# A change to a kernel

A Trainium2 kernel in raw Bass. Each change is traced through the code before it is run; then its result is given, and at the end why.

## The inputs

From the reference program:

~~~python
kernel_name = 'mk_decoder_preln_d4_seqx_r8_7ec63b'
~~~

The reference program's inputs, by name, type and shape:

~~~text
x: float32 [1, 1024, 128]
ctx_1024: float32 [1, 6404, 128]
mask_BxS2_bf1: bool [1, 6404]
mask_Bx1x1xS2_ik0: int32 [1, 1, 1, 6404]
L0_attn_W_Q: float32 [128, 128]
L0_attn_W_K: float32 [128, 128]
L0_attn_W_V: float32 [128, 128]
L0_attn_W_O: float32 [128, 128]
L0_xattn_Wq: float32 [128, 1024]
L0_xattn_bq: float32 [1024]
L0_xattn_Wk: float32 [128, 1024]
L0_xattn_bk: float32 [1024]
L0_xattn_Wv: float32 [128, 1024]
L0_xattn_bv: float32 [1024]
L0_xattn_Wo: float32 [1024, 128]
L0_xattn_bo: float32 [128]
L0_ffn_w1_w: float32 [512, 128]
L0_ffn_w1_s: float32 [512]
L0_ffn_w2_w: float32 [512, 128]
L0_ffn_w2_s: float32 [512]
L0_ffn_h1_w: float32 [512, 512]
L0_ffn_h1_s: float32 [512]
L0_ffn_h2_w: float32 [512, 512]
L0_ffn_h2_s: float32 [512]
L0_ffn_w3_w: float32 [128, 512]
L0_ffn_w3_s: float32 [128]
L1_attn_Wq: float32 [128, 1024]
L1_attn_bq: float32 [1024]
L1_attn_Wk: float32 [128, 1024]
L1_attn_bk: float32 [1024]
L1_attn_Wv: float32 [128, 1024]
L1_attn_bv: float32 [1024]
L1_attn_Wo: float32 [1024, 128]
L1_attn_bo: float32 [128]
L1_xattn_Wq: float32 [128, 128]
L1_xattn_Wkv: float32 [128, 256]
L1_ffn_W1: float32 [512, 128]
L1_ffn_b1: float32 [512]
L1_ffn_W2: float32 [128, 512]
L1_ffn_b2: float32 [128]
L2_attn_W_in: float32 [192, 128]
L2_attn_W_gate: float32 [192, 128]
L2_attn_conv_w: float32 [192, 1, 4]
L2_attn_conv_b: float32 [192]
L2_attn_W_out: float32 [128, 192]
L2_attn_rg_in_w: float32 [192, 192]
L2_attn_rg_in_b: float32 [192]
L2_attn_rg_gate_w: float32 [192, 192]
L2_attn_rg_gate_b: float32 [192]
L2_attn_forget_lambda: float32 [192]
L2_attn_mlp_gate_w: float32 [192, 128]
L2_attn_mlp_up_w: float32 [192, 128]
L2_attn_mlp_down_w: float32 [128, 192]
L2_attn_norm1_w: float32 [128]
L2_attn_norm2_w: float32 [128]
L2_xattn_Wq: float32 [128, 128]
L2_xattn_Wk: float32 [128, 128]
L2_xattn_Wv: float32 [128, 128]
L2_xattn_Wo: float32 [128, 128]
L2_ffn_sim_matrix: float32 [128, 16]
L2_ffn_gates: float32 [16]
L2_ffn_q_proj: float32 [16, 128, 128]
L2_ffn_k_proj: float32 [16, 128, 128]
L2_ffn_v_proj: float32 [16, 128, 128]
L2_ffn_o_proj: float32 [16, 128, 128]
L3_attn_W_Q: float32 [8, 16, 16]
L3_attn_W_K: float32 [8, 16, 16]
L3_attn_W_V: float32 [8, 16, 16]
L3_attn_W_G: float32 [128, 128]
L3_attn_W_O: float32 [128, 128]
L3_attn_gn_weight: float32 [128]
L3_attn_gn_bias: float32 [128]
L3_xattn_Wq: float32 [128, 128]
L3_xattn_bq: float32 [128]
L3_xattn_Wk: float32 [128, 128]
L3_xattn_bk: float32 [128]
L3_xattn_Wv: float32 [128, 128]
L3_xattn_bv: float32 [128]
L3_xattn_Wo: float32 [128, 128]
L3_xattn_bo: float32 [128]
L3_ffn_gate: float32 [128, 8]
L3_ffn_experts_w1: float32 [8, 128, 512]
L3_ffn_experts_w2: float32 [8, 512, 128]
L3_ffn_experts_w3: float32 [8, 128, 512]
~~~

## The kernel

This version passes the check below. Parts that the changes do not touch are left out, as marked.

~~~python
from contextlib import ExitStack
import math
import numpy as np
import concourse.bass as bass
from concourse import mybir
F32 = mybir.dt.float32
BF16 = mybir.dt.bfloat16
I32 = mybir.dt.int32
U32 = mybir.dt.uint32
ALU = mybir.AluOpType
ACT = mybir.ActivationFunctionType
AX = mybir.AxisListType.X
D = 128
S = 1024
HALF = 512
TOK_TILES = S // 128
CHUNK = 512
TPC = CHUNK // 128
# ... lines 19 to 21 left out
HALVES = [slice(h * HALF, (h + 1) * HALF) for h in range(S // HALF)]
# ... lines 23 to 25 left out
    def up(self):
        self.n += 1
        return self.sem, 1
# ... lines 29 to 31 left out
    def at(self, k):
        assert k > 0
        return self.sem, self.base + k
# ... lines 35 to 41 left out
        self.nc, self.ctx, self.semaphores, self.idle, self.tiles = nc, ctx, {}, [], 0
        self.ps = ctx.enter_context(nc.psum_tensor("ps", [128, 8, HALF], F32))
# ... lines 44 to 55 left out
    def tile(self, stack, name, shape, dt=F32):
        self.tiles += 1
        return stack.enter_context(self.nc.sbuf_tensor(f"{name}_{self.tiles}", list(shape), dt))
    def load(self, stack, arrived, name, src, shape=None, dt=F32):
# ... lines 60 to 67 left out
    nc, ps, C = k.nc, k.ps, k.consts
# ... lines 69 to 107 left out
def ffn_ternary_gated(k, io, X, stack):
    nc, ps = k.nc, k.ps
    F = io["L0_ffn_w1_w"].shape[1]
    T = F // 128
    arrived, gate_mm, gated, up_mm, upped, one_mm, first, two_mm, second, down_mm, x_added = k(
# ... lines 113 to 124 left out
        for half, sl in enumerate(HALVES):
# ... lines 126 to 136 left out
        for half, sl in enumerate(HALVES):
# ... lines 138 to 142 left out
        for half, sl in enumerate(HALVES):
# ... lines 144 to 148 left out
        for half, sl in enumerate(HALVES):
# ... lines 150 to 154 left out
        for half, sl in enumerate(HALVES):
# ... lines 156 to 158 left out
        for half, sl in enumerate(HALVES):
# ... lines 160 to 162 left out
        for half, sl in enumerate(HALVES):
# ... lines 164 to 167 left out
        for half, sl in enumerate(HALVES):
# ... lines 169 to 172 left out
        for half, sl in enumerate(HALVES):
# ... lines 174 to 179 left out
    nc, ps = k.nc, k.ps
# ... lines 181 to 204 left out
def ffn_ternary_gelu(k, io, X, stack):
    nc, ps = k.nc, k.ps
    F = io["L1_ffn_W1"].shape[1]
    T = F // 128
# ... lines 209 to 218 left out
    first = ternary(k, arrived.all(), w1[:], work[:, 0, :], s[:, 0, :], 4, "w1")
# ... lines 220 to 223 left out
        for half, sl in enumerate(HALVES):
# ... lines 225 to 227 left out
        for half, sl in enumerate(HALVES):
# ... lines 229 to 233 left out
        for half, sl in enumerate(HALVES):
# ... lines 235 to 238 left out
        for half, sl in enumerate(HALVES):
# ... lines 240 to 244 left out
def recurrent_block(k, io, X, stack):
    nc, ps = k.nc, k.ps
    R, T = io["L2_attn_W_in"].shape[1] // 2, 2
    K = io["L2_attn_conv_w"].shape[-1]
# ... lines 249 to 283 left out
        for half, sl in enumerate(HALVES):
# ... lines 285 to 287 left out
        for half, sl in enumerate(HALVES):
# ... lines 289 to 291 left out
        for half, sl in enumerate(HALVES):
# ... lines 293 to 298 left out
        for half, sl in enumerate(HALVES):
# ... lines 300 to 304 left out
        for half, sl in enumerate(HALVES):
# ... lines 306 to 308 left out
        for half, sl in enumerate(HALVES):
# ... lines 310 to 312 left out
        for half, sl in enumerate(HALVES):
# ... lines 314 to 316 left out
        for half, sl in enumerate(HALVES):
# ... lines 318 to 354 left out
        for half, sl in enumerate(HALVES):
# ... lines 356 to 359 left out
        for half, sl in enumerate(HALVES):
# ... lines 361 to 367 left out
        for half, sl in enumerate(HALVES):
# ... lines 369 to 371 left out
        for half, sl in enumerate(HALVES):
            for m in range(T):
                nc.tensor.matmul(ps[0:R, 2 * half + m, :], lhsT=m_up[:, m * R:(m + 1) * R], rhs=h[:, sl], start=True, stop=True).then_inc(*up_mm.up())
        for half, sl in enumerate(HALVES):
# ... lines 376 to 380 left out
        for half, sl in enumerate(HALVES):
# ... lines 382 to 385 left out
        for half, sl in enumerate(HALVES):
# ... lines 387 to 390 left out
        for half, sl in enumerate(HALVES):
            nc.vector.wait_ge(*down_mm.at(half + 1))
            nc.vector.tensor_tensor(x[:, sl], x[:, sl], ps[:, 4 + 2 * half, :], ALU.add).then_inc(*x_down.up())
        for half, sl in enumerate(HALVES):
# ... lines 395 to 400 left out
    nc, ps = k.nc, k.ps
# ... lines 402 to 424 left out
    nc, ps = k.nc, k.ps
# ... lines 426 to 445 left out
    nc, ps = k.nc, k.ps
    E, F = io["L3_ffn_experts_w1"].shape[0], io["L3_ffn_experts_w1"].shape[2]
    T = F // 128
    (gate_in, expert_in0, expert_in1, numbered, zeroed, logits_mm, logits_set, topped, step, exped, chosen, gate_mm, gated, up_mm, upped,
     down_mm, weighed, x_added) = k("weights", "expert_in0", "expert_in1", "numbered", "zeroed", "logits_mm", "logits_set", "topped", "step",
# ... lines 451 to 566 left out
        for half, sl in enumerate(HALVES):
# ... lines 568 to 572 left out
def output_projection(k, O, weight, parts, X, stack, after, weights_in, bias=None):
    nc, ps = k.nc, k.ps
# ... lines 575 to 609 left out
    nc, ps = k.nc, k.ps
# ... lines 611 to 633 left out
    nc, ps = k.nc, k.ps
# ... lines 635 to 638 left out
        for half, sl in enumerate(HALVES):
            nc.tensor.matmul(ps[:, bank + half, :], lhsT=w[:], rhs=h[:, sl], start=True, stop=True).then_inc(*plain_mm.up())
        for half, sl in enumerate(HALVES):
            nc.tensor.matmul(ps[:, bank + 2 + half, :], lhsT=w_turned[:], rhs=h[:, sl], start=True, stop=True).then_inc(*turned_mm.up())
    def dve():
        for half, sl in enumerate(HALVES):
            nc.vector.wait_ge(*plain_mm.at(half + 1))
            nc.vector.tensor_tensor(a[:, sl], ps[:, bank + half, :], cos[:, sl], ALU.mult).then_inc(*rotating.up())
        for half, sl in enumerate(HALVES):
            nc.vector.wait_ge(*turned_mm.at(half + 1))
            nc.vector.tensor_tensor(b[:, sl], ps[:, bank + 2 + half, :], sin[:, sl], ALU.mult).then_inc(*rotating.up())
        for half, sl in enumerate(HALVES):
# ... lines 651 to 658 left out
STEPS = [(half, j) for half in range(2) for j in range(4 * half + 4)]
def causal_products(k, heads, Q, K, V, dv, O, cos_heads=None, heads_in=None):
    nc, ps = k.nc, k.ps
# ... lines 662 to 664 left out
    with ExitStack() as stack:
        A = k.tile(stack, "A", [128, 4, HALF])
# ... lines 667 to 683 left out
        def products(head, n):
            half, kt = STEPS[n]
            g, slot, s = 12 * head + n, n % 4, head % 2
            if 4 <= n < 8:
                nc.tensor.wait_ge(*beside.at(4 * head + n - 3))
            else:
                nc.tensor.wait_ge(*diagonal.at(8 * head + (n if n < 4 else n - 4) + 1))
            for j in range(4):
                if half * 4 + j >= kt:
                    mm = nc.tensor.matmul(ps[:, 4 + 2 * s + half, j * dv:(j + 1) * dv], lhsT=A[:, slot, j * 128:(j + 1) * 128],
                                          rhs=V[:, kt, head, :], start=False, stop=True, skip_group_check=True)
            mm.then_inc(*product_mm.up())
# ... lines 696 to 780 left out
def cosformer(k, io, X, stack):
    nc, ps = k.nc, k.ps
    H = 16
# ... lines 784 to 791 left out
    V = k.tile(stack, "V", [128, TOK_TILES, H, d + 1])
    O = k.tile(stack, "O", [128, TOK_TILES, H * d])
# ... lines 794 to 809 left out
    with ExitStack() as inner:
        bqk = k.tile(inner, "bqk", [128, 2, 2])
        den = k.tile(inner, "den", [128, 4, 4])
        Q, K = (k.tile(inner, n, [128, 2, S]) for n in ("Q", "K"))
# ... lines 814 to 816 left out
def retention(k, io, X, stack):
    nc, ps = k.nc, k.ps
    H = D // 16
# ... lines 820 to 826 left out
    V = k.tile(stack, "V", [128, TOK_TILES, H, d])
    O = k.tile(stack, "O", [128, TOK_TILES, D])
    normed = layer_norm(k, X, h, tmp)
    values = values_by_token(k, h, w["W_V"], H, d, V, [arrived.all(), normed[0], normed[1]])
    scratch = nc.dram_tensor("retention_heads", (2, D, S), F32, kind="Internal").ap()
# ... lines 832 to 834 left out
    with ExitStack() as inner:
        Q, K = (k.tile(inner, n, [128, 2, S]) for n in ("Q", "K"))
# ... lines 837 to 839 left out
        causal_products(k, H, Q, K, V, d, O, heads_in=scratch)
    G = TOK_TILES * H
# ... lines 842 to 867 left out
        for half, sl in enumerate(HALVES):
            nc.tensor.matmul(ps[:, 2 + half, :], lhsT=w["W_G"][:], rhs=h[:, sl], start=True, stop=True).then_inc(*swish_mm.up())
        for half, sl in enumerate(HALVES):
# ... lines 871 to 873 left out
        for half, sl in enumerate(HALVES):
# ... lines 875 to 877 left out
        for half, sl in enumerate(HALVES):
# ... lines 879 to 883 left out
        for half, sl in enumerate(HALVES):
# ... lines 885 to 889 left out
def softmax_heads(k, Q, K, values, dv, O, heads, causal, heads_in, stack):
    nc, ps = k.nc, k.ps
    scored, shaded, maxed, exp_done, inverse, turned, act_turned, dve_turned, multiplied, out_done, head_in = k(
        "scored", "shaded", "maxed", "exp_done", "inverse", "turned", "act_turned", "dve_turned", "multiplied", "out_done", "head_in")
    N, room = heads * TOK_TILES, Q.shape[1]
# ... lines 895 to 908 left out
        for head in range(heads if heads_in else 0):
# ... lines 910 to 953 left out
    def act():
        for n in range(N + 2):
            if n < N:
                width = tiles_of(n) * 128
                scores = ps[:, 2 * (n % 2):2 * (n % 2) + 2, :].rearrange("p a b -> p (a b)")[:, 0:width]
# ... lines 959 to 964 left out
    def dve():
        for n in range(N + 3):
            if n < N:
                width = tiles_of(n) * 128
                scores = ps[:, 2 * (n % 2):2 * (n % 2) + 2, :].rearrange("p a b -> p (a b)")[:, 0:width]
# ... lines 970 to 991 left out
def causal_attention(k, io, X, stack):
    nc, ps = k.nc, k.ps
    H = 16
# ... lines 995 to 999 left out
    V = k.tile(stack, "V", [128, TOK_TILES, H, d])
    O = k.tile(stack, "O", [128, TOK_TILES, D])
    room = 4
    Q, K = (k.tile(stack, n, [128, room, S]) for n in ("Q", "K"))
# ... lines 1004 to 1007 left out
    scratch = nc.dram_tensor("rope_heads", (2, D, S), F32, kind="Internal").ap()
# ... lines 1009 to 1012 left out
    done = softmax_heads(k, Q, K, lambda head, j: V[:, j, head, :], d, O, H, True, scratch, stack)
    k.barrier()
    output_projection(k, O, lambda f: w["W_O"][:], 1, X, stack, done, arrived.all())
def attention_of_experts(k, io, X, stack):
    nc, ps = k.nc, k.ps
# ... lines 1018 to 1030 left out
    Q, K, Vt = (k.tile(stack, n, [128, 1, S]) for n in ("Q", "K", "Vt"))
    V = k.tile(stack, "V", [128, TOK_TILES, D])
    O = k.tile(stack, "O", [128, TOK_TILES, D])
# ... lines 1034 to 1144 left out
        for half in range(2):
# ... lines 1146 to 1159 left out
        for half in range(2):
# ... lines 1161 to 1174 left out
    done = softmax_heads(k, Q, K, lambda head, j: V[:, j, :], D, O, 1, False, None, stack)
# ... lines 1176 to 1191 left out
        for half, sl in enumerate(HALVES):
# ... lines 1193 to 1211 left out
        self.Q = dram("Q", (heads, self.rows, S), self.dt)
        self.V = dram("V", (self.chunks, heads, 128, TPC * self.dv), F32)
# ... lines 1214 to 1266 left out
    nc, ps = k.nc, k.ps
    H, d, dv = A.H, A.d, A.dv
    F = H * d
    T, width = F // 128, min(HALF, F)
# ... lines 1271 to 1392 left out
    nc, ps = k.nc, k.ps
# ... lines 1394 to 1400 left out
        T = A.H * A.d // 128
# ... lines 1402 to 1449 left out
def cross_heads(k, A, stack):
    nc, ps = k.nc, k.ps
    H, d, dv, rows, dt, G, C = A.H, A.d, A.dv, A.rows, A.dt, A.groups, A.chunks
# ... lines 1453 to 1459 left out
    units = [(g, start) for g in range(TPC // G) for start in range(0, S, piece)]
# ... lines 1461 to 1464 left out
     negated, rows_mm, rows_set, sums_mm, sums_out, sums_stored, out_copied, out_stored, zeroed) = k(
# ... lines 1466 to 1472 left out
    Pr = k.tile(stack, "Pr", [128, 2 * TPC, S])
    Oc = k.tile(stack, "Oc", [128, S])
    if own_sum:
        Ps, Dc = k.tile(stack, "Ps", [128, S]), k.tile(stack, "Dc", [1, S])
    if softmax:
        Kn, Qn = k.tile(stack, "Kn", [128, 2, CHUNK], BF16), k.tile(stack, "Qn", [128, S], BF16)
        mx, red = k.tile(stack, "mx", [128, TOK_TILES]), k.tile(stack, "red", [128, 2, TOK_TILES])
# ... lines 1480 to 1556 left out
    def pe():
        def scores(j, t, z, zn):
            T = TPC * j + t
            b = T % 2
            if T >= 2:
                nc.tensor.wait_ge(*exp_done.at(T - 1))
            for half, sl in enumerate(HALVES):
                mm = nc.tensor.matmul(ps[:, 2 * b + half, :], lhsT=Kc[:, z, t * 128:(t + 1) * 128], rhs=Qc[:, sl], start=True, stop=not wide)
                if wide:
                    mm = nc.tensor.matmul(ps[:, 2 * b + half, :], lhsT=Ka[:, zn, t * 128:(t + 1) * 128], rhs=Qa[:, sl], start=False, stop=True)
            mm.then_inc(*scored.up())
        def maxima(i, q, z):
            M = 8 * i + q
            if M >= 2:
                nc.tensor.wait_ge(*reduced.at(M - 1))
            mm = nc.tensor.matmul(ps[:, 4 + q % 2, :], lhsT=Qn[:, q * 128:(q + 1) * 128], rhs=Kn[:, z, :], start=True, stop=not wide)
            if wide:
                mm = nc.tensor.matmul(ps[:, 4 + q % 2, :], lhsT=Qa0[:, q * 128:(q + 1) * 128], rhs=Ka[:, z, :], start=False, stop=True)
            mm.then_inc(*maxima_mm.up())
# ... lines 1576 to 1736 left out
    nc, ps = k.nc, k.ps
    H, d, G = A.H, A.d, A.groups
    T, per_tile, width = H * d // 128, 128 // d, 128 // G
# ... lines 1740 to 1798 left out
        for half, sl in enumerate(HALVES):
# ... lines 1800 to 1806 left out
        for half, sl in enumerate(HALVES):
# ... lines 1808 to 1817 left out
    A = Cross(k.nc, io, name, heads, d, split, softmax, masked)
# ... lines 1819 to 1825 left out
class Context:
# ... lines 1827 to 1833 left out
        self.t = k.tile(stack, "ctx", [128, self.padded])
# ... lines 1835 to 1839 left out
    def keys_in(self, c):
        return min(CHUNK, self.n_keys - CHUNK * c)
def masked_context(k, io, ctx, mask, stack):
    nc, ps = k.nc, k.ps
# ... lines 1844 to 1912 left out
def cross_0(k, io, X, stack):
    nc, ps, ctx = k.nc, k.ps, k.context
    P, C, KT, d = 8, ctx.chunks, ctx.tiles, 64
    N, LAG = P * C, C + 1
    scale = 1.0 / math.sqrt(d)
    (weights, zeroed, constant_mm, constant_set, reduced, key_mm, value_mm, query_mm, maxima_mm, rows_mm, sums_mm, out_mm, key_set, key_copied, value_set,
     query_set, query_copied, merged, rows_step, rows_set, sums_set, scored, exp_done, weighed, acc_copied, summed0, summed1, inverse_step, x_added) = k(
# ... lines 1920 to 1929 left out
    Q, Qb = k.tile(stack, "Q", [128, 3, S]), k.tile(stack, "Qb", [128, 2, S], BF16)
    Qa, ones = k.tile(stack, "Qa", [128, 2, S], BF16), k.tile(stack, "ones", [128, 128], BF16)
    Pr = k.tile(stack, "Pr", [128, 4, 2, 2, HALF])
    Ps0, Ps1 = k.tile(stack, "Ps0", [128, 2, 2, HALF]), k.tile(stack, "Ps1", [128, 2, 2, HALF])
    Ur, over = k.tile(stack, "Ur", [128, S]), k.tile(stack, "over", [128, S])
    mx, red, neg = k.tile(stack, "mx", [128, 8, 2]), k.tile(stack, "red", [128, 2, 8, 2]), k.tile(stack, "neg", [128, 8, 2])
    mz = k.tile(stack, "mz", [128, 8, 2, 64], BF16)
    ones_f, zero_row = k.tile(stack, "ones_f", [128, 64]), k.tile(stack, "zero_row", [1, HALF], BF16)
    out_bias = k.tile(stack, "out_bias", [128, 1])
    head = lambda a: slice(64 * a, 64 * a + 64)
# ... lines 1940 to 1953 left out
    def pe():
        taken = {0: [], 2: [], 4: []}
        def take_banks(b, *when_free):
            for mark in taken[b]:
                nc.tensor.wait_ge(*mark)
            taken[b] = when_free
        def maxima(i, q):
            b = maxima_bank(i, q)
            take_banks(b, reduced.at(8 * i + q + 1))
            if q == 0:
                nc.tensor.wait_ge(*key_copied.at(i + 1))
                nc.tensor.wait_ge(*query_copied.at(i // C + 1))
            n = ctx.keys_in(i % C)
            for a in range(2):
                mm = nc.tensor.matmul(ps[:, b + a, 0:n], lhsT=Qb[head(a), i // C % 2, q * 128:(q + 1) * 128], rhs=Kb[head(a), i % 2, 0:n], start=True, stop=True)
            mm.then_inc(*maxima_mm.up())
        def scores(j, s, half):
            t, p = KT * (j // C) + TPC * (j % C) + s, j // C
            if s == 0 and half == 0:
                nc.tensor.wait_ge(*key_set.at(j + 1))
                if j % C == 0:
                    nc.tensor.wait_ge(*query_set.at(p + 1))
                    nc.tensor.wait_ge(*rows_set.at(p + 1))
            take_banks(2 * half, exp_done.at(2 * t + half + 1))
            sl = HALVES[half]
            for a in range(2):
                nc.tensor.matmul(ps[:, 2 * half + a, :], lhsT=Kr[head(a), j % 16, s * 128:(s + 1) * 128], rhs=Q[head(a), p % 3, sl], start=True, stop=False)
            for a in range(2):
                mm = nc.tensor.matmul(ps[:, 2 * half + a, :], lhsT=ones[head(a), :], rhs=Qa[head(a), p % 2, sl], start=False, stop=True)
            mm.then_inc(*scored.up())
        def products(t):
            p, kt = t // KT, t % KT
            j = p * C + kt // TPC
            if kt == 0:
                if p:
                    nc.tensor.wait_ge(*acc_copied.at(p))
                for half in range(2):
                    nc.tensor.matmul(ps[:, 6 + half, :], lhsT=zero_row[:, 0:128], rhs=zero_row[:], start=True, stop=True, skip_group_check=True)
            if kt % TPC == 0:
                nc.tensor.wait_ge(*value_set.at(j + 1))
            for half in range(2):
                nc.tensor.wait_ge(*exp_done.at(2 * t + half + 1))
                for a in range(2):
                    at = (kt % TPC) * 128 + 64 * a
                    mm = nc.tensor.matmul(ps[head(a), 6 + half, :], lhsT=Vc[:, j % 3, at:at + 64], rhs=Pr[:, t % 4, half, a, :], start=False, stop=True, skip_group_check=True)
            mm.then_inc(*weighed.up())
# ... lines 2000 to 2022 left out
        def sums(p):
            take_banks(4, sums_set.at(p + 1))
            nc.tensor.wait_ge(*summed0.at(KT * (p + 1)))
            nc.tensor.wait_ge(*summed1.at(KT * (p + 1)))
# ... lines 2027 to 2043 left out
        for g, j, steps in turns():
            for s in range(steps):
                t = KT * (j // C) + TPC * (j % C) + s
                items = maxima_at(g, s, steps)
# ... lines 2048 to 2066 left out
    def act():
        def exponential(j, s, half):
            t = KT * (j // C) + TPC * (j % C) + s
            nc.scalar.wait_ge(*scored.at(2 * t + half + 1))
            if t >= 4:
                nc.scalar.wait_ge(*weighed.at(t - 3))
# ... lines 2073 to 2076 left out
            kt = t % KT
            nc.scalar.activation(Pr[:, t % 4, half].rearrange("p a n -> p (a n)"), ps[:, 2 * half:2 * half + 2, :].rearrange("p a n -> p (a n)"), ACT.Exp,
                                 bias=key_bias[:, kt:kt + 1]).then_inc(*exp_done.up())
        pair = ps[:, 4:6, :].rearrange("p a n -> p (a n)")
        for g, j, steps in turns():
            for s in range(steps):
# ... lines 2083 to 2086 left out
                if p is not None:
                    nc.scalar.wait_ge(*weighed.at(KT * (p + 1)))
                    if p:
                        nc.scalar.wait_ge(*out_mm.at(p))
                    nc.scalar.copy(Ur[:], ps[:, 6:8, :].rearrange("p a n -> p (a n)")).then_inc(*acc_copied.up())
                if s == 0 and g + 1 < N:
                    i = g + 1
                    nc.scalar.wait_ge(*key_mm.at(i + 1))
                    if i >= 16:
                        nc.scalar.wait_ge(*scored.at(2 * (KT * ((i - 16) // C) + min(KT, TPC * ((i - 16) % C + 1)))))
                    nc.scalar.activation(Kr[:, i % 16, :], ps[:, 4, :], ACT.Identity, bias=bk[:, i // C:i // C + 1]).then_inc(*key_set.up())
                    if i >= 2:
                        nc.scalar.wait_ge(*maxima_mm.at(8 * (i - 1)))
                    nc.scalar.activation(Kb[:, i % 2, :], ps[:, 4, :], ACT.Identity, bias=bk[:, i // C:i // C + 1]).then_inc(*key_copied.up())
                if s == 0 and 0 <= j + 1 < N:
                    n = 128 * ctx.tiles_in((j + 1) % C)
                    nc.scalar.wait_ge(*value_mm.at(j + 2))
                    if j + 1 >= 3:
                        nc.scalar.wait_ge(*weighed.at(KT * ((j - 2) // C) + min(KT, TPC * ((j - 2) % C + 1))))
                    nc.scalar.copy(Vc[:, (j + 1) % 3, 0:n], ps[:, 5, 0:n]).then_inc(*value_set.up())
                p = pair_for(g, s, C, 1)
                if p is not None:
                    nc.scalar.wait_ge(*rows_mm.at(p + 1))
                    if p >= 2:
                        nc.scalar.wait_ge(*scored.at(2 * KT * (p - 1)))
                    nc.scalar.copy(Qa[:, p % 2, :], pair).then_inc(*rows_set.up())
                p = pair_for(g, s, LAG + C, 1)
                if p is not None:
# ... lines 2115 to 2117 left out
                    nc.scalar.copy(over[:], pair).then_inc(*sums_set.up())
    def dve():
        nc.vector.memset(ones[:], 1.0)
        nc.vector.memset(ones_f[:], 1.0)
        nc.vector.memset(zero_row[:], 0.0).then_inc(*zeroed.up())
# ... lines 2123 to 2130 left out
        for g, j, steps in turns():
            for s in range(steps):
                for q in maxima_at(g, s, steps):
                    nc.vector.wait_ge(*maxima_mm.at(8 * g + q + 1))
                    if g >= 2 and q == 0:
                        nc.vector.wait_ge(*merged.at(g - 1))
                    nc.vector.tensor_reduce(red[:, g % 2, q, :], ps[:, maxima_bank(g, q):maxima_bank(g, q) + 2, 0:ctx.keys_in(g % C)], AX, ALU.max).then_inc(*reduced.up())
                p = pair_for(g, s, -1, 1)
                if p is not None:
                    nc.vector.wait_ge(*query_mm.at(p + 1))
                    if p >= 3:
                        nc.vector.wait_ge(*scored.at(2 * KT * (p - 2)))
# ... lines 2143 to 2148 left out
                p = pair_for(g, s, LAG + C + 2, 1)
# ... lines 2150 to 2153 left out
                p = pair_for(g, s, LAG + C + 2, 2)
# ... lines 2155 to 2162 left out
            if 0 <= g < N:
                nc.vector.wait_ge(*reduced.at(8 * (g + 1)))
                if g % C == 0:
                    nc.vector.tensor_copy(mx[:], red[:, g % 2]).then_inc(*merged.up())
                else:
                    nc.vector.wait_ge(*merged.at(g))
                    nc.vector.tensor_tensor(mx[:], mx[:], red[:, g % 2], ALU.max).then_inc(*merged.up())
# ... lines 2170 to 2179 left out
    def pool():
        for g, j, steps in turns():
            for s in range(steps):
                if 0 <= j < N:
                    t = KT * (j // C) + TPC * (j % C) + s
                    into, src = Ps0[:, j // C % 2], Pr[:, t % 4, 0]
                    nc.gpsimd.wait_ge(*exp_done.at(2 * t + 1))
                    if t % KT == 0:
                        if t >= 2 * KT:
# ... lines 2189 to 2193 left out
                    into, src = Ps1[:, j // C % 2], Pr[:, t % 4, 1]
                    nc.gpsimd.wait_ge(*exp_done.at(2 * t + 2))
                    if t % KT == 0:
                        if t >= 2 * KT:
# ... lines 2198 to 2203 left out
                if p is not None:
                    nc.gpsimd.wait_ge(*query_set.at(p + 1))
                    if p >= 2:
                        nc.gpsimd.wait_ge(*maxima_mm.at(8 * C * (p - 1)))
# ... lines 2208 to 2213 left out
class SmallCross:
    def __init__(self, k, io, stack, name, softmax, masked, w, bias, out):
# ... lines 2216 to 2221 left out
        self.Q = dram("Q", (len(TERMS), self.H, self.d, S), BF16)
# ... lines 2223 to 2227 left out
        self.V = k.tile(stack, "V", [128, k.context.tiles, self.H, self.dv])
# ... lines 2229 to 2232 left out
    nc, ctx = k.nc, k.context
    src, fill = A.masked
    mask_zeroed, mask_in, mask_step = k("mask_zeroed", "mask_in", "mask_step")
    C = ctx.chunks
# ... lines 2237 to 2266 left out
class SmallKeys:
    def __init__(self, k, A, stack, banks):
        nc = k.nc
        self.k, self.A, self.banks = k, A, banks
# ... lines 2271 to 2279 left out
        nc, A, z = self.k.nc, self.A, c % 2
# ... lines 2281 to 2286 left out
        nc, A, z = self.k.nc, self.A, c % 2
# ... lines 2288 to 2294 left out
        nc, ps, ctx = self.k.nc, self.k.ps, self.k.context
# ... lines 2296 to 2308 left out
    def take_off(self, c, e, add):
        nc, ps, A, ctx = self.k.nc, self.k.ps, self.A, self.k.context
# ... lines 2311 to 2319 left out
        add(A.V[:, c * TPC:c * TPC + n, :, 0:8], ps[:, vb, 0:n * 128].rearrange("p (j h d) -> p j h d", h=A.H, d=8), None).then_inc(*self.value_out.up())
    def dve(self, c):
        nc, A, z, ctx = self.k.nc, self.A, c % 2, self.k.context
        Kf, parts, rest, split = self.Kf[:, z, :], self.parts[:, z], self.rest[:], self.split
        first = 5 * c
        nc.vector.wait_ge(*self.key_out.at(c + 1))
        if A.softmax:
# ... lines 2327 to 2333 left out
            for t in range(c * TPC, c * TPC + ctx.tiles_in(c)):
                column = A.V[:, t, :, 8:9].rearrange("p h a -> p (h a)")
# ... lines 2336 to 2339 left out
        nc.vector.wait_ge(*split.at(first + 1))
        nc.vector.tensor_tensor(rest, Kf, parts[:, 0], ALU.subtract).then_inc(*split.up())
        nc.vector.wait_ge(*split.at(first + 2))
        nc.vector.tensor_copy(parts[:, 1], rest).then_inc(*split.up())
        nc.vector.wait_ge(*split.at(first + 3))
        nc.vector.tensor_tensor(Kf, rest, parts[:, 1], ALU.subtract).then_inc(*split.up())
        nc.vector.wait_ge(*split.at(first + 4))
        nc.vector.tensor_copy(parts[:, 2], Kf).then_inc(*split.up())
def small_keys(k, A):
    nc, ctx = k.nc, k.context
    with ExitStack() as stack:
        keys = SmallKeys(k, A, stack, lambda c: (2 * (c % 2), 2 * (c % 2) + 1))
        def add(dst, src, bias):
            if bias is None:
                return nc.scalar.copy(dst, src)
            return nc.scalar.activation(dst, src, ACT.Identity, bias=bias[:, 0:1])
        for c in range(ctx.chunks):
            keys.sp(c)
            if c:
                keys.store(c - 1)
            keys.pe(c)
            keys.take_off(c, nc.scalar, add)
            keys.dve(c)
        keys.store(ctx.chunks - 1)
        k.barrier(keys.weights, *keys.keep_in, *A.key_stored)
def small_queries(k, A, X, Q):
    nc, ps = k.nc, k.ps
    weights, query_mm, query_out, split, query_stored, query_in, rows_set = k(
        "weights", "query_mm", "query_out", "split", "query_stored", "query_in", "query_rows")
    with ExitStack() as stack:
# ... lines 2370 to 2379 left out
        def dve():
            if A.softmax:
                for a in range(2):
                    nc.vector.memset(Q[64 * a + 32:64 * a + 36], 1.0).then_inc(*rows_set.up())
                nc.vector.wait_ge(*rows_set.at(2))
                for a in range(2):
                    nc.vector.memset(Q[64 * a + 32:64 * a + 34], 0.0).then_inc(*rows_set.up())
# ... lines 2387 to 2397 left out
            nc.vector.tensor_tensor(Qf[:], rest[:], parts[:, 1], ALU.subtract).then_inc(*split.up())
            nc.vector.wait_ge(*split.at(4))
            nc.vector.tensor_copy(parts[:, 2], Qf[:]).then_inc(*split.up())
        def sp():
            for part in range(3):
                nc.sync.wait_ge(*split.at(2 * part + 1))
                for g, (p, _) in enumerate(TERMS):
                    if p == part:
                        nc.sync.dma_start(A.Q[g].rearrange("h r n -> (h r) n"), parts[:, p, :]).then_inc(*query_stored.dma())
            nc.sync.wait_ge(*query_stored.dmas(len(TERMS)))
            for p in range(8):
                for a in range(2):
                    for lo, hi, t0, t1 in A.term_rows():
                        nc.sync.dma_start(Q[64 * a + lo:64 * a + hi, p, :], A.Q[t0:t1, 2 * p + a]).then_inc(*query_in.dma())
        pe()
        dve()
        sp()
        k.barrier(weights, query_stored, query_in)
def small_fetch(k, A, Kp, p, key_in):
    nc = k.nc
    for a in range(2):
        for lo, hi, t0, t1 in A.term_rows():
            nc.sync.dma_start(Kp[64 * a + lo:64 * a + hi, p % 3, :], A.K[t0:t1, 2 * p + a]).then_inc(*key_in.dma())
        if A.softmax:
            nc.sync.dma_start(Kp[64 * a + 32:64 * a + 36, p % 3, :], A.key_rows).then_inc(*key_in.dma())
# ... lines 2423 to 2434 stand in the diff
    head = lambda a: slice(64 * a, 64 * a + A.rows)
    def turns():
# ... lines 2437 to 2458 stand in the diff
        for p in range(P - 3, P):
            store(p)
    def store(p):
        nc.sync.wait_ge(*out_copied.at(p + 1))
        for half, sl in enumerate(HALVES):
            for a in range(2):
# ... lines 2465 to 2566 stand in the diff
                nc.vector.wait_ge(*merged.at(g))
                nc.vector.tensor_tensor(mx[:], mx[:], red[:, g % 2], ALU.max).then_inc(*merged.up())
            if g % C == C - 1:
                p = g // C
                nc.vector.wait_ge(*merged.at(g + 1))
                nc.vector.tensor_scalar(neg[:], mx[:], -1.0, None, ALU.mult).then_inc(*rows_step.up())
                nc.vector.wait_ge(*rows_step.at(3 * p + 1))
                if p:
                    nc.vector.wait_ge(*rows_mm.at(p))
                nc.vector.tensor_copy(mz[:, :, :, 0], neg[:]).then_inc(*rows_step.up())
                nc.vector.wait_ge(*rows_step.at(3 * p + 2))
                nc.vector.tensor_tensor(mz[:, :, :, 1], neg[:], mz[:, :, :, 0], ALU.subtract).then_inc(*rows_step.up())
    sp()
    pe()
    act()
    dve()
    k.barrier(*key_in, *out_stored)
def small_sigmoid(k, A, Q, Kp, key_in, stack):
    nc, ps, ctx = k.nc, k.ps, k.context
    P, KT = 8, ctx.tiles
    T = P * KT
    U = -(-4 * T // 3)
    scored, sigmoid_done, weighed, out_copied, out_stored0, out_stored1, zeroed = k(
        "scored", "sigmoid_done", "weighed", "out_copied", "out_stored0", "out_stored1", "zeroed")
    out_stored = (out_stored0, out_stored1)
    Pr = k.tile(stack, "Pr", [128, 18, HALF])
    Oc = k.tile(stack, "Oc", [128, 2, HALF])
    zero_row = k.tile(stack, "zero_row", [1, HALF], BF16)
    head = lambda a: slice(64 * a, 64 * a + A.rows)
    def sp():
        for p in range(1, P):
            nc.sync.wait_ge(*key_in[(p - 1) % 3].dmas(2 * ((p - 1) // 3 + 1)))
            if p >= 3:
                nc.sync.wait_ge(*scored.at(-(-4 * KT * (p - 2) // 3)))
            small_fetch(k, A, Kp, p, key_in[p % 3])
            if p >= 3:
                store(p - 3)
        for p in range(P - 3, P):
            store(p)
    def store(p):
        nc.sync.wait_ge(*out_copied.at(p + 1))
        for half, sl in enumerate(HALVES):
            for a in range(2):
                at = 32 * (2 * half + a)
                nc.sync.dma_start(A.O[2 * p + a, :, sl], Oc[at:at + 8, p % 2, :]).then_inc(*out_stored[p % 2].dma())
    def pe():
        def scores(u):
            if u >= 2:
                nc.tensor.wait_ge(*sigmoid_done.at(u - 1))
            for i in range(3 * u, min(3 * u + 3, 4 * T)):
                t, half, a = i // 4, i // 2 % 2, i % 2
                p, kt = t // KT, t % KT
                if kt == 0 and i % 4 == 0:
                    nc.tensor.wait_ge(*key_in[p % 3].dmas(2 * (p // 3 + 1)))
                mm = nc.tensor.matmul(ps[:, 3 * (u % 2) + i % 3, :], lhsT=Kp[head(a), p % 3, kt * 128:(kt + 1) * 128], rhs=Q[head(a), p, HALVES[half]], start=True, stop=True)
            mm.then_inc(*scored.up())
        def products(t):
            p, kt = t // KT, t % KT
            if kt == 0:
                if p >= 2:
                    nc.tensor.wait_ge(*out_copied.at(p - 1))
                nc.tensor.matmul(ps[:, 6 + p % 2, :], lhsT=zero_row[:, 0:128], rhs=zero_row[:], start=True, stop=True, skip_group_check=True)
            nc.tensor.wait_ge(*sigmoid_done.at((4 * t + 3) // 3 + 1))
            for i in range(4 * t, 4 * t + 4):
                half, a = i // 2 % 2, i % 2
                at = 32 * (2 * half + a)
                mm = nc.tensor.matmul(ps[at:at + 8, 6 + p % 2, :], lhsT=A.V[:, kt, 2 * p + a, :], rhs=Pr[:, i % 18, :], start=False, stop=True, skip_group_check=True)
            mm.then_inc(*weighed.up())
        nc.tensor.wait_ge(*zeroed.at(1))
        done = 0
        for u in range(U):
            scores(u)
            while done < T and (4 * done + 3) // 3 <= u - 2:
                products(done)
                done += 1
        for t in range(done, T):
            products(t)
    def act():
        done = 0
        for u in range(U):
            n = min(3, 4 * T - 3 * u)
            nc.scalar.wait_ge(*scored.at(u + 1))
            if u >= 6:
                nc.scalar.wait_ge(*weighed.at((3 * u + 2 - 18) // 4 + 1))
            slot = 3 * u % 18
            nc.scalar.activation(Pr[:, slot:slot + n, :].rearrange("p a n -> p (a n)"), ps[:, 3 * (u % 2):3 * (u % 2) + n, :].rearrange("p a n -> p (a n)"),
                                 ACT.Sigmoid).then_inc(*sigmoid_done.up())
    def dve():
        nc.vector.memset(zero_row[:], 0.0).then_inc(*zeroed.up())
        for p in range(P):
            nc.vector.wait_ge(*weighed.at(KT * (p + 1)))
            if p >= 2:
                nc.vector.wait_ge(*out_stored[p % 2].dmas(4 * (p // 2)))
            nc.vector.tensor_copy(Oc[:, p % 2, :], ps[:, 6 + p % 2, :]).then_inc(*out_copied.up())
# ... lines 2661 to 2666 left out
    nc, ps, io = k.nc, k.ps, A.io
# ... lines 2668 to 2697 left out
        for half, sl in enumerate(HALVES):
# ... lines 2699 to 2706 left out
        for half, sl in enumerate(HALVES):
# ... lines 2708 to 2714 left out
def cross_2(k, io, X, stack):
    A = SmallCross(k, io, stack, "L2", False, None, ("L2_xattn_Wq", "L2_xattn_Wk", "L2_xattn_Wv"), None, ("L2_xattn_Wo", None))
    small_keys(k, A)
    Q, Kp = k.tile(stack, "Q", [128, 8, S], BF16), k.tile(stack, "Kp", [128, 3, k.context.padded], BF16)
    key_in = k("key_in0", "key_in1", "key_in2")
    small_fetch(k, A, Kp, 0, key_in[0])
    small_queries(k, A, X, Q)
    with ExitStack() as inner:
        small_sigmoid(k, A, Q, Kp, key_in, inner)
    small_output(k, A, X, stack)
def cross_3(k, io, X, stack):
    A = SmallCross(k, io, stack, "L3", True, (io["mask_Bx1x1xS2_ik0"], -1e9), ("L3_xattn_Wq", "L3_xattn_Wk", "L3_xattn_Wv"),
                   ("L3_xattn_bq", "L3_xattn_bk", "L3_xattn_bv"), ("L3_xattn_Wo", "L3_xattn_bo"))
    key_rows(k, A)
    small_keys(k, A)
    Q, Kp = k.tile(stack, "Q", [128, 8, S], BF16), k.tile(stack, "Kp", [128, 3, k.context.padded], BF16)
    key_in = k("key_in0", "key_in1", "key_in2")
    small_fetch(k, A, Kp, 0, key_in[0])
    small_queries(k, A, X, Q)
    with ExitStack() as inner:
        small_softmax(k, A, Q, Kp, key_in, inner)
    small_output(k, A, X, stack)
class Constants:
    def __init__(self, k, stack):
        nc = k.nc
        made, copied = k("made", "copied")
        self.mean, self.ident = k.tile(stack, "mean", [128, 128]), k.tile(stack, "ident", [128, 128])
        self.eps, self.one_eps = k.tile(stack, "eps", [128, 1]), k.tile(stack, "one_eps", [128, 1])
        self.zero = k.tile(stack, "zero", [1, HALF])
# ... lines 2744 to 2751 left out
        nc.gpsimd.memset(self.below[:], 0.0).then_inc(*made.up())
        nc.gpsimd.wait_ge(*made.at(1))
        nc.gpsimd.affine_select(out=self.ident[:], in_=self.ident[:], compare_op=ALU.not_equal, fill=1.0, base=0,
                                pattern=[[-1, 128]], channel_multiplier=1).then_inc(*made.up())
# ... lines 2756 to 2759 left out
        nc.vector.wait_ge(*made.at(2))
        nc.vector.tensor_copy(self.ident16[:], self.ident[:]).then_inc(*copied.up())
def build(nc, io, counts, layers):
    with ExitStack() as ctx:
        k = Kernel(nc, ctx)
        x_in, x_out = k("x_in", "x_out")
        X = k.load(ctx, x_in, "X", io["x"])
# ... lines 2767 to 2784 left out
def kernel(**inputs):
# ... lines 2786 to 2788 left out
    for name, a in inputs.items():
# ... lines 2790 to 2809 left out
    def program(counts):
        nc = bacc.Bacc("TRN2", target_bir_lowering=False, num_devices=1)
        io = {n: nc.dram_tensor(n + "_dram", a.shape, mybir.dt.from_np(a.dtype), kind="ExternalInput").ap()
              for n, a in arrays.items()}
# ... lines 2814 to 2819 left out
    r = run_bass_kernel_spmd(nc, [{n + "_dram": a for n, a in arrays.items()}], core_ids=[0])
# ... lines 2821 to 2868 left out
~~~

## The check

Each version is built for the chip and then run in the instruction-level simulator with its race detector on. The run must end, and the outputs must be finite and agree with the reference within bounds. A version can fail by a data race, a semaphore race, a deadlock, NaN or inf, wrong values, a read of memory that it has not written, or a refusal by the build. The simulator fills memory that was never written with NaN and refuses most reads of bytes that still belong to an earlier tile.

## Change 1, to the kernel above

~~~diff
--- before.py
+++ after.py
@@ -2423,12 +2423,14 @@
 def small_softmax(k, A, Q, Kp, key_in, stack):
     nc, ps, ctx = k.nc, k.ps, k.context
     P, C, KT = 8, ctx.chunks, ctx.tiles
-    N, LAG = P * C, C + 1
+    N, LAG, T = P * C, C + 1, P * KT
+    first = lambda v: 3 * (v // 2) + 2 * (v % 2)
+    step_of = lambda i: 2 * (i // 3) + (i % 3 == 2)
     scored, exp_done, weighed, maxima_mm, reduced, merged, rows_step, rows_mm, rows_set, out_copied, out_stored0, out_stored1, zeroed = k(
         "scored", "exp_done", "weighed", "maxima_mm", "reduced", "merged", "rows_step", "rows_mm", "rows_set",
         "out_copied", "out_stored0", "out_stored1", "zeroed")
     out_stored = (out_stored0, out_stored1)
-    Pr = k.tile(stack, "Pr", [128, 4, 2, 2, HALF])
+    Pr = k.tile(stack, "Pr", [128, 18, HALF])
     Oc = k.tile(stack, "Oc", [128, 2, HALF])
     mx, red, neg = k.tile(stack, "mx", [128, 8, 2]), k.tile(stack, "red", [128, 2, 8, 2]), k.tile(stack, "neg", [128, 8, 2])
     mz, zero_row = k.tile(stack, "mz", [128, 8, 2, 2], BF16), k.tile(stack, "zero_row", [1, HALF], BF16)
@@ -2437,22 +2439,14 @@
         for g in range(N + LAG + 1):
             j = g - LAG
             yield g, j, (ctx.tiles_in(j % C) if 0 <= j < N else TPC)
-    red_flat = red[:].rearrange("p z q a -> p z (q a)")
-    def units(i):
-        if i < LAG:
-            return [(2 * q, 2, (4, 0, 2)[(8 * i + q) % 3]) for q in range(8)]
-        sizes = (2, 1, 2, 1, 2, 1, 2, 1, 2, 1, 1) if (i - LAG) % 2 == 0 else (1, 2, 1, 2, 1, 2, 1, 2, 1, 2, 1)
-        return [(sum(sizes[:u]), n, 4 if (u + i - LAG) % 2 == 0 else 7) for u, n in enumerate(sizes)]
-    def unit_number(i, u):
-        return 8 * i + u if i < LAG else 8 * LAG + 11 * (i - LAG) + u
     def maxima_at(g, s, steps):
-        n = len(units(g)) if g < N else 0
+        n = 8 if g < N else 0
         return range(n * s // steps, n * (s + 1) // steps)
     def sp():
         for p in range(1, P):
             nc.sync.wait_ge(*key_in[(p - 1) % 3].dmas(6 * ((p - 1) // 3 + 1)))
             if p >= 3:
-                nc.sync.wait_ge(*scored.at(2 * KT * (p - 2)))
+                nc.sync.wait_ge(*scored.at(step_of(4 * KT * (p - 2) - 1) + 1))
             small_fetch(k, A, Kp, p, key_in[p % 3])
             if p >= 3:
                 store(p - 3)
@@ -2465,102 +2459,109 @@
                 at = 32 * (2 * half + a)
                 nc.sync.dma_start(A.O[2 * p + a, :, sl], Oc[at:at + 9, p % 2, :]).then_inc(*out_stored[p % 2].dma())
     def pe():
-        taken = {0: None, 2: None, 4: None, 7: None}
+        taken = {3: None, 5: None}
         def take_banks(b, when_free):
             if taken[b]:
                 nc.tensor.wait_ge(*taken[b])
             taken[b] = when_free
-        def maxima(i, u):
-            first, n, b = units(i)[u]
-            p = i // C
-            take_banks(b, reduced.at(unit_number(i, u) + 1))
-            if i % C == 0 and u == 0:
+        def maxima(i, q):
+            p, b = i // C, 3 + 2 * (q % 2)
+            take_banks(b, reduced.at(8 * i + q + 1))
+            if i % C == 0 and q == 0:
                 nc.tensor.wait_ge(*key_in[p % 3].dmas(6 * (p // 3 + 1)))
             keys = ctx.keys_in(i % C)
             at = (i % C) * CHUNK
-            for item in range(first, first + n):
-                q, a = item // 2, item % 2
-                mm = nc.tensor.matmul(ps[:, b + item - first, 0:keys], lhsT=Q[head(a), p, q * 128:(q + 1) * 128], rhs=Kp[head(a), p % 3, at:at + keys], start=True, stop=True)
+            for a in range(2):
+                mm = nc.tensor.matmul(ps[:, b + a, 0:keys], lhsT=Q[head(a), p, q * 128:(q + 1) * 128], rhs=Kp[head(a), p % 3, at:at + keys], start=True, stop=True)
             mm.then_inc(*maxima_mm.up())
-        def scores(j, s, half):
-            p, kt = j // C, TPC * (j % C) + s
-            t = KT * p + kt
-            if kt == 0 and half == 0:
-                nc.tensor.wait_ge(*rows_set.at(2 * p + 2))
-            take_banks(2 * half, exp_done.at(2 * t + half + 1))
-            for a in range(2):
-                mm = nc.tensor.matmul(ps[:, 2 * half + a, :], lhsT=Kp[head(a), p % 3, kt * 128:(kt + 1) * 128], rhs=Q[head(a), p, HALVES[half]], start=True, stop=True)
+        def scores(v):
+            if v >= 2:
+                nc.tensor.wait_ge(*exp_done.at(v - 1))
+            for i in range(first(v), first(v + 1)):
+                t, half, a = i // 4, i // 2 % 2, i % 2
+                p, kt = t // KT, t % KT
+                if kt == 0 and i % 4 == 0:
+                    nc.tensor.wait_ge(*rows_set.at(2 * p + 2))
+                mm = nc.tensor.matmul(ps[:, i % 3, :], lhsT=Kp[head(a), p % 3, kt * 128:(kt + 1) * 128], rhs=Q[head(a), p, HALVES[half]], start=True, stop=True)
             mm.then_inc(*scored.up())
         def products(t):
             p, kt = t // KT, t % KT
             if kt == 0:
                 if p:
                     nc.tensor.wait_ge(*out_copied.at(p))
-                nc.tensor.matmul(ps[:, 6, :], lhsT=zero_row[:, 0:128], rhs=zero_row[:], start=True, stop=True, skip_group_check=True)
+                nc.tensor.matmul(ps[:, 7, :], lhsT=zero_row[:, 0:128], rhs=zero_row[:], start=True, stop=True, skip_group_check=True)
+            nc.tensor.wait_ge(*exp_done.at(step_of(4 * t + 3) + 1))
             for half in range(2):
-                nc.tensor.wait_ge(*exp_done.at(2 * t + half + 1))
                 for a in range(2):
                     at = 32 * (2 * half + a)
-                    mm = nc.tensor.matmul(ps[at:at + 9, 6, :], lhsT=A.V[:, kt, 2 * p + a, :], rhs=Pr[:, t % 4, half, a, :], start=False, stop=True, skip_group_check=True)
+                    mm = nc.tensor.matmul(ps[at:at + 9, 7, :], lhsT=A.V[:, kt, 2 * p + a, :], rhs=Pr[:, (4 * t + 2 * half + a) % 18, :], start=False, stop=True, skip_group_check=True)
             mm.then_inc(*weighed.up())
         def rows(p):
             nc.tensor.wait_ge(*rows_step.at(3 * p + 3))
-            take_banks(4, rows_set.at(2 * p + 2))
+            take_banks(3, rows_set.at(2 * p + 2))
+            take_banks(5, rows_set.at(2 * p + 2))
             for q in range(8):
                 for a in range(2):
                     mm = nc.tensor.matmul(ps[64 * a + 32:64 * a + 34, 4 + q // 4, (q % 4) * 128:(q % 4 + 1) * 128], lhsT=mz[:, q, a, :], rhs=k.consts.ident16[:], start=True, stop=True)
             mm.then_inc(*rows_mm.up())
         nc.tensor.wait_ge(*zeroed.at(1))
+        made = done = 0
         for g, j, steps in turns():
             for s in range(steps):
                 t = KT * (j // C) + TPC * (j % C) + s
+                ready = [v for v in range(made, made + 4) if 0 <= j < N and first(v + 1) - 1 <= 4 * t + 3]
+                made += len(ready)
                 items = maxima_at(g, s, steps)
-                for u in items[:1]:
-                    maxima(g, u)
-                if 0 <= j < N:
-                    scores(j, s, 0)
-                for u in items[1:2]:
-                    maxima(g, u)
-                if 0 <= j < N:
-                    scores(j, s, 1)
-                for u in items[2:]:
-                    maxima(g, u)
-                if j >= 0 and 0 < t <= KT * P and (j < N or s == 0):
-                    products(t - 1)
+                for q in items[:1]:
+                    maxima(g, q)
+                for v in ready[:2]:
+                    scores(v)
+                for q in items[1:]:
+                    maxima(g, q)
+                for v in ready[2:]:
+                    scores(v)
+                while step_of(4 * done + 3) <= made - 3:
+                    products(done)
+                    done += 1
                 if s == 1 and g % C == 0 and 0 < g <= N:
                     rows(g // C - 1)
+        for t in range(done, T):
+            products(t)
     def act():
+        made = 0
         for g, j, steps in turns():
             for s in range(steps):
                 t = KT * (j // C) + TPC * (j % C) + s
-                for half in range(2):
-                    if 0 <= j < N:
-                        nc.scalar.wait_ge(*scored.at(2 * t + half + 1))
-                        if t >= 4:
-                            nc.scalar.wait_ge(*weighed.at(t - 3))
-                        nc.scalar.activation(Pr[:, t % 4, half].rearrange("p a n -> p (a n)"), ps[:, 2 * half:2 * half + 2, :].rearrange("p a n -> p (a n)"),
-                                             ACT.Exp).then_inc(*exp_done.up())
+                while 0 <= j < N and first(made + 1) - 1 <= 4 * t + 3:
+                    i, n = first(made), first(made + 1) - first(made)
+                    nc.scalar.wait_ge(*scored.at(made + 1))
+                    if i + n - 1 >= 18:
+                        nc.scalar.wait_ge(*weighed.at((i + n - 1 - 18) // 4 + 1))
+                    nc.scalar.activation(Pr[:, i % 18:i % 18 + n, :].rearrange("p a n -> p (a n)"), ps[:, i % 3:i % 3 + n, :].rearrange("p a n -> p (a n)"),
+                                         ACT.Exp).then_inc(*exp_done.up())
+                    made += 1
                 if s == 1 and g % C == 0 and 0 < g <= N:
                     p = g // C - 1
                     nc.scalar.wait_ge(*rows_mm.at(p + 1))
                     for a in range(2):
                         at = 64 * a + 32
                         nc.scalar.copy(Q[at:at + 2, p, :], ps[at:at + 2, 4:6, :].rearrange("p a n -> p (a n)")).then_inc(*rows_set.up())
-                if s == 0 and j > 0 and j % C == 0:
+                if j > 0 and j % C == 0 and s == (2 if j < N else 0):
                     p = j // C - 1
                     nc.scalar.wait_ge(*weighed.at(KT * (p + 1)))
                     if p >= 2:
                         nc.scalar.wait_ge(*out_stored[p % 2].dmas(4 * (p // 2)))
-                    nc.scalar.copy(Oc[:, p % 2, :], ps[:, 6, :]).then_inc(*out_copied.up())
+                    nc.scalar.copy(Oc[:, p % 2, :], ps[:, 7, :]).then_inc(*out_copied.up())
     def dve():
         nc.vector.memset(zero_row[:], 0.0).then_inc(*zeroed.up())
         for g in range(N):
             if g >= 2:
                 nc.vector.wait_ge(*merged.at(g - 1))
-            for u, (first, n, b) in enumerate(units(g)):
-                nc.vector.wait_ge(*maxima_mm.at(unit_number(g, u) + 1))
-                nc.vector.tensor_reduce(red_flat[:, g % 2, first:first + n], ps[:, b:b + n, 0:ctx.keys_in(g % C)], AX, ALU.max).then_inc(*reduced.up())
-            nc.vector.wait_ge(*reduced.at(unit_number(g + 1, 0)))
+            for q in range(8):
+                b = 3 + 2 * (q % 2)
+                nc.vector.wait_ge(*maxima_mm.at(8 * g + q + 1))
+                nc.vector.tensor_reduce(red[:, g % 2, q, :], ps[:, b:b + 2, 0:ctx.keys_in(g % C)], AX, ALU.max).then_inc(*reduced.up())
+            nc.vector.wait_ge(*reduced.at(8 * g + 8))
             if g % C == 0:
                 nc.vector.tensor_copy(mx[:], red[:, g % 2]).then_inc(*merged.up())
             else:
~~~

### Trace

1. Hunks in order.
- Head: adds `T`, `first`, `step_of`. `Pr` goes from [128,4,2,2,512] to [128,18,512] F32. The helpers `units` and `unit_number` go, and `maxima_at` counts 8 items.
- `sp`: the refetch of `Kp` waits on `scored` at a step number.
- `pe`: maxima use banks 3,4 and 5,6; scores use banks 0..2 in steps of 2 and 1 items; products use bank 7; `rows` takes keys 3 and 5 and writes banks 4,5. The products loop runs on `made`/`done`.
- `act`: exponentials go by step; the `Oc` copy reads bank 7 and moves to `s == 2` when `j < N`.
- `dve`: reduces 8 pairs of banks per turn.

2. Step arithmetic. `first` gives 0,2,3,5,6,8,..., so even v covers two items and odd v one. `step_of`: items 0,1 give 0; item 2 gives 1; items 3,4 give 2; item 5 gives 3. The two functions agree.

3. Do scores overwrite unread banks? v=0 uses banks 0,1; v=1 bank 2; v=2 (items 3,4) banks 0,1 again. `scores(v)` waits `exp_done.at(v - 1)`, which means exponentials 0..v-2 are finished. For v=2 that is exponential 0, the reader of banks 0,1. The slice `ps[:, i % 3:i % 3 + n, :]` is 0:2 or 2:3. That line closes the question.

4. `Pr` slots. 18 is a multiple of 3, so a step never wraps: items 15,16 take slots 15,16 and item 17 takes slot 17. Step 12 holds items 18,19 and overwrites items 0,1. The test `i + n - 1 >= 18` gives 19, and the wait is `weighed.at((19-18)//4+1)` = 1, so product 0 is finished. Step 14 (items 21,22) overwrites 3,4 and waits `weighed.at((22-18)//4+1)` = 2, covering products 0 and 1. Reuse is guarded. `Pr` grows from 32 KiB to 36 KiB per partition; the space total cannot be formed from the printed lines.

5. Maxima banks. q even uses 3,4 and q odd 5,6. `take_banks(b, reduced.at(8 * i + q + 1))` makes q=2 wait for the reduction of q=0. DVE reads `ps[:, b:b + 2, ...]` with the same b after `maxima_mm.at(8 * g + q + 1)`. Counts match at 8 per turn, and `reduced.at(8 * g + 8)` precedes the merge. `red[:, g % 2, q, :]` is [128,2], matching a reduction over [128,2,keys].

6. `rows` writes banks 4 and 5, belonging to keys 3 and 5. Both are taken, so the latest reductions are awaited, and the next maxima on either key wait `rows_set.at(2 * p + 2)`, after both ACT copies from `ps[at:at + 2, 4:6, :]`. Bank 6 is not written by `rows`. No unordered access appears here.

7. Is the count in `sp` right? For p=3 the last item of pair 0 is 4*KT-1, and `scored.at(step_of(...)+1)` says that the step holding it is finished. PE matmuls complete in program order, so maxima of pair 0, issued earlier, are finished as well. The slot of `Kp` is free.

8. Does the last step exist? Steps end at item counts congruent to 0 or 2 mod 3, and 4T = 32*KT. With KT congruent to 2 mod 3, 4T is 1 mod 3 and the last item would never be scored. The value of KT is in omitted lines, so this stays conditional.

9. The moved `Oc` copy against the products. At the start of pair p, PE has `if kt == 0: if p: nc.tensor.wait_ge(*out_copied.at(p))`. The p-th increment comes from ACT at the turn j = p*C, under `s == (2 if j < N else 0)`. In that iteration the `while` loop of exponentials for t = KT*p+2 stands before the copy.
When does PE issue `products(KT*p)`? The condition is `step_of(4 * done + 3) <= made - 3`. As an arithmetic example take KT=12, p=1, done=12: `step_of(51)` = 2*17 = 34.
- s=0, t=12: items up to 51 are complete. `first(34)` = 51 and `first(35)` = 53, so made = 34, and 34 <= 31 is false.
- s=1, t=13: the bound is 55. v=34 ends at 52, v=35 at 53, v=36 at 55, v=37 at 57-1=56, which is too far. So made = 37, and 34 <= 34 is true. `products(12)` is issued at s=1.

10. Does this depend on KT? Let B = 4*KT*p and b = B//3. After s=1 there are B+8 items available.
- B = 3b: `step_of(B+3)` = 2b+2; made = 2b+5; made-3 = 2b+2. True.
- B = 3b+1: item 3(b+1)+1 gives 2b+2; 3b+9 items give made = 2b+6; 2b+3 is enough. True.
- B = 3b+2: item 3(b+1)+2 gives 2b+3; 3b+10 items give made = 2b+6; 2b+3. True.
So for every residue PE reaches `products(KT*p)` no later than s=1. Earlier products meet the condition sooner, so `done` has arrived there.

11. Follow both queues from there, p=1, KT=12. PE has issued scores 0..36, so `scored` can reach 37. It then stands at `out_copied.at(1)`. The scores of t=14 come later in its program; matmuls stay in program order, so they are not reached.
ACT performs its s=1 exponentials up to step 36, needing `scored` 37. Can a `Pr` wait stop it sooner? Step 36 ends at item 55 and waits `weighed.at((55-18)//4+1)` = 10, from product 9, already issued. At s=2 its loop runs step 37: items up to 59, `first(38)-1` = 56 <= 59. It waits `scored.at(38)`. ScalarE is strict FIFO, so the copy behind this wait cannot start. PE needs the copy; ACT needs score step 37. Neither moves.

12. Can anything else break the cycle? `out_copied` is incremented only by that copy, and `scored` only by `scores(v)`. The removed placement, `s == 0`, had put the copy in the iteration before PE's `products(t - 1)` at s=1; the new one comes one iteration too late. If a first chunk had fewer than three tiles, the copy would never be issued at all, another hang.

13. Before this point (pair 0), products skip the `out_copied` wait, and `rows(0)` at g=C, s=1 needs only `rows_step` and reductions already feasible. ACT's wait for `rows_mm` at that place is met because LAG = C+1 keeps j negative there. The program therefore reaches pair 1.

14. Weighing. PSUM banks, `Pr` slots and `Kp` reuse close by their waits. The tail for KT congruent to 2 mod 3 is conditional and later. The cycle between `out_copied.at(1)` on PE and the next `scored` step on ACT is certain for every KT and every schedule, and is met at the second head pair. The forecast is a deadlock.

Verdict before the run: it deadlocks (chance of passing: 3 in 100).

### Result

The version deadlocked.

~~~text
DeadlockException: Deadlock detected!
simulate(): machine quiescent with 46 timeline(s) still parked — deadlock:
  core 0 I-39567: parked on SemWait { wait: SyncWait { sync_type: semaphore, id: 128, ant_name: Some("turned_32"), wait_mode: sem_ge_imm, wait_value: Some(597), wait_reg: None }, receive_overhead_ns: 0 }
  core 0 I-40948: parked on SemWait { wait: SyncWait { sync_type: semaphore, id: 128, ant_name: Some("turned_32"), wait_mode: sem_ge_imm, wait_value: Some(597), wait_reg: None }, receive_overhead_ns: 29 }
~~~

## Trying a fix

Steps 9 to 11 found this cycle. Both printed waits, `turned_32` at 597, fit `out_copied.at(1)`: `store(0)` on SP and `products(KT)` on PE; the base of 596 is likely. ACT's copy must precede step s=2's exponentials, so it belongs at s=0.

~~~diff
--- before.py
+++ after.py
@@ -2547,5 +2547,5 @@
                         at = 64 * a + 32
                         nc.scalar.copy(Q[at:at + 2, p, :], ps[at:at + 2, 4:6, :].rearrange("p a n -> p (a n)")).then_inc(*rows_set.up())
-                if j > 0 and j % C == 0 and s == (2 if j < N else 0):
+                if s == 0 and j > 0 and j % C == 0:
                     p = j // C - 1
                     nc.scalar.wait_ge(*weighed.at(KT * (p + 1)))
~~~

At s=0 ACT needs only scores already issued and product KT*p-1, which PE issues at that iteration's end. PE reaches `products(KT*p)` at s=1, after the copy is reachable. Placing it at s=0 also avoids a wait behind the `rows` copy and serves short chunks. No space is added. The hidden risk is an unscored last item if KT is 2 modulo 3; the other counts close. Chance of passing: 82 in 100.

The patched version passed the check.

The pass confirms that the cycle is gone; no chip ran the patched version. The patch cures the fault by restoring the copy's old line, and gives up the later placement. The base of 596 rested on left-out lines. "so it belongs at s=0" is too strong: s=1 also precedes the s=2 exponentials. "needs only" omits the `out_stored` wait for p >= 2. The last copy, at j = N, waits for product T-1, which PE issues after its turn loop and not at that iteration's end. Also, a `rows` copy shares that turn only if C is 1.

## Why change 1 failed

The rule that decides is wait order across two in-order queues: nothing ahead of a drain may need work that its consumer issues after waiting for that drain. It follows from two facts on the Trainium skill's PSUM page: ScalarE's queue is a strict FIFO, and matmuls start and complete in program order. Before the change, the `Oc` copy at `s == 0` came an iteration before PE's first wait for it. A chip would hang too (not run).

The trace in hindsight. The forecast was right, by the right cause. Steps 9 to 11 decided it, and the one-line repair at the copy confirms them. One detail in step 9 is false: "items up to 51 are complete". There `made` is 34 and `first(34)` is 51, so items 0 to 50 are covered and item 51 waits for step 34; the comparison 34 <= 31 stands. The residue table in step 10 recounts correctly.

Step 8's doubt rested on KT, in left-out lines. The patched version keeps the step functions and passes, so KT is not 2 modulo 3 in the checked case. The pass also settles the `Pr` space doubt of step 4. Step 12's short-chunk hang was conditional. It also limits step 14's "for every KT": the named cycle needs a first chunk of three tiles or more, since with fewer the copy is never issued.

To carry over. When a PSUM drain is moved later in one engine's unrolled loop, find the iteration where the other engine first waits for that drain. Then check that nothing ahead of the drain needs work issued after that wait.
